# A change to a kernel

A Trainium2 kernel in raw Bass. Each change is traced through the code before it is run; then its result is given, and at the end why.

## The inputs

From the reference program:

~~~python
kernel_name = 'mk_prb_d1_jaxref_r8_455eb1'
~~~

The reference program's inputs, by name, type and shape:

~~~text
L0_attn_hidden_states: float32 [1, 1024, 512]
L0_attn_in_proj_w: float32 [18560, 512]
L0_attn_conv_w: float32 [10240, 1, 4]
L0_attn_conv_b: float32 [10240]
L0_attn_dt_bias: float32 [128]
L0_attn_A_log: float32 [128]
L0_attn_D: float32 [128]
L0_attn_norm_w: float32 [8192]
L0_attn_out_proj_w: float32 [512, 8192]
L0_ffn_c1_w: float32 [16, 512]
L0_ffn_c2_w: float32 [1792, 16]
L0_ffn_w1: float32 [1792, 512]
L0_ffn_w2t: float32 [1792, 512]
~~~

## The kernel

This version passes the check below. Parts that the changes do not touch are left out, as marked.

~~~python
from contextlib import ExitStack
import concourse.bass as bass
from concourse import mybir
F32 = mybir.dt.float32
BF16 = mybir.dt.bfloat16
F32R = mybir.dt.float32r
ALU = mybir.AluOpType
ACT = mybir.ActivationFunctionType
AX = mybir.AxisListType
P = 128
L = 1024
HID = 512
KT = HID // P
NH = 128
HD = 64
DIN = NH * HD
G = 8
N = 128
CW = 4
HG = NH // G
GC = HG * HD
XT = GC // P
WT = XT + 2
HALVES = 2
TH = L // HALVES
CH = TH // P
# ... lines 27 to 30 left out
RANK = 16
FT = INTER // P
NBT = P // BLK
# ... lines 34 to 39 stand in the diff
PARTS = 3
PAIRS = P // 2
SEG = PAIRS + PARTS * HG
ROWS = SEG + PARTS
FAR = -1.0e30
UNITS = HALVES * G
CELLS = UNITS * CH
PIECES = 4
AHEAD = 3
ORDER = [("x", 2), ("x", 3), ("z", 0), ("x", 4),
# ... lines 50 to 52 left out
TILES = len(ORDER)
PLACES = [[0, 1, 2, 3], [4, 5, 6, 7, 8], [9, 10, 11, 12], [13, 14, 15, 16, 17]]
def bc(ap, axis, shape):
    return ap.unsqueeze(axis).broadcast_to(shape)
def build(nc, hidden, wp, wdt, cw, cb, dt_bias, a_log, d_skip, norm_w, wout, c1, c2, w1, w2, out):
    sets = ExitStack()
    with sets:
        def sb(ctx, name, shape, dt=F32):
            return ctx.enter_context(nc.sbuf_tensor(name, shape, dt))
        def pb(ctx, name, shape, dt=F32):
            return ctx.enter_context(nc.psum_tensor(name, shape, dt))
        def sem(name):
            return sets.enter_context(nc.semaphore(name))
        cs_dram = nc.dram_tensor("cs_scratch", [PARTS, NH, L], BF16, kind="Internal").ap()
# ... lines 67 to 75 stand in the diff
        wxs = sb(sets, "wxs", [P, AHEAD, KT, P])
        cws = sb(sets, "cws", [P, G, WT, CW])
        cbs = sb(sets, "cbs", [P, G, WT])
        nws = sb(sets, "nws", [P, G, XT])
        dch = sb(sets, "dch", [P, G, XT])
        wxp = sb(sets, "wxp", [P, 2, 2, KT, P], F32R)
        segl = sb(sets, "segl", [ROWS, 2, CH, P], BF16)
        segr = sb(sets, "segr", [ROWS, HG, P], BF16)
        d_w = [sem(f"d_w{b}") for b in range(AHEAD)]
# ... lines 85 to 96 stand in the diff
        def _(sp):
            first[0](sp)
            second[0](sp)
        @block.tensor
        def _(pe):
            first[1](pe)
            second[1](pe)
        @block.scalar
        def _(act):
            first[2](act)
            second[2](act)
        @block.gpsimd
        def _(pool):
            first[3](pool)
            second[3](pool)
        @block.vector
        def _(dve):
            first[4](dve)
# ... lines 115 to 126 stand in the diff
        dtb = sb(ctx, "dtb", [P, NH])
        aneg = sb(ctx, "aneg", [P, NH])
        stats = sb(ctx, "stats", [P, NT, 6])
        mv = sb(ctx, "mv", [P, NT, 2])
        rstd = sb(ctx, "rstd", [P, NT])
        xn = sb(ctx, "xn", [P, 2, HID])
# ... lines 133 to 162 left out
        s_part = sem("p_part")
        s_split = sem("p_split")
# ... lines 165 to 182 left out
        s_mt, s_mc, s_in, s_hm, s_hh, s_hl = sem("p_mt"), sem("p_mc"), sem("p_in"), sem("p_hm"), sem("p_hh"), sem("p_hl")
        s_o, s_add = sem("p_o"), sem("p_add")
        inner = banks[0]
# ... lines 186 to 191 stand in the diff
            return (xnz if t < CH else xn1)[:, :, (t % CH) * P:(t % CH + 1) * P]
        def total(t):
            return banks[1 + t % CH // 2][:, (t % 2) * HID:(t % 2 + 1) * HID]
# ... lines 195 to 203 left out
        def halfbank(n):
            return inner[:, (n % 2) * TH:(n % 2 + 1) * TH]
        def sync(sp):
# ... lines 207 to 213 left out
            sp.dma_start(dtb[:], bc(dt_bias, 0, [P, NH])).then_inc(s_wdt, 16)
            sp.dma_start(aneg[:], bc(a_log, 0, [P, NH])).then_inc(s_wdt, 16)
            sp.dma_start(cws[:].rearrange("p g t k -> p g (t k)"), cw).then_inc(d_const, 16)
            sp.dma_start(cbs[:], cb).then_inc(d_const, 16)
            sp.dma_start(nws[:], norm_w).then_inc(d_const, 16)
            for e in range(2):
                sp.dma_start(dch[e * HD:(e + 1) * HD], d_skip[e].unsqueeze(0).broadcast_to([HD, G, XT])
                             ).then_inc(d_const, 16)
# ... lines 222 to 227 stand in the diff
                sp.dma_start(wxs[:, k], wp[0, k]).then_inc(d_w[k], 16)
            sp.wait_ge(w_lo, CREDIT + 1)
            sp.dma_start(wxs[:, 0], wp[0, AHEAD]).then_inc(d_w[0], 16)
            sp.wait_ge(s_add, NT)
            sp.dma_start(rest_dram, rest[:].rearrange("p c n -> p (c n)")).then_inc(d_rest, 16)
        def gpsimd(pool):
            def low(i):
                pool.wait_ge(s_hi, i + 1)
                pool.tensor_tensor(wxp[:, i % 2, 1], wxs[:, i % AHEAD], wxp[:, i % 2, 0], ALU.subtract).then_inc(s_lo, 1)
# ... lines 237 to 263 left out
            pool.affine_select(out=segr[:], in_=segr[:], compare_op=ALU.is_ge, fill=FAR, base=0,
                               pattern=[[0, HG], [1, P]], channel_multiplier=-2).then_inc(s_mask, 1)
            pool.wait_ge(s_mask, 4)
            pool.affine_select(out=segl[:], in_=segl[:], compare_op=ALU.is_ge, fill=0.0, base=1,
                               pattern=[[0, 2], [0, CH], [-1, P]], channel_multiplier=2).then_inc(s_stage, 1)
            pool.wait_ge(s_stage, 1)
            pool.memset(segr[PAIRS:], 0.0).then_inc(s_stage, 1)
            pool.wait_ge(s_stage, 2)
            pool.memset(segl[PAIRS:], 1.0).then_inc(s_mask, 1)
# ... lines 273 to 282 stand in the diff
                                   base=-PAIRS - m * HG, pattern=[[-1, HG], [0, P]],
                                   channel_multiplier=1).then_inc(s_mask, 1)
            for n in range(STEPS):
                low_hidden(n)
# ... lines 287 to 292 stand in the diff
                    pool.tensor_copy(v[:].rearrange("p c (g e t) -> p (c g) e t", g=G, e=2),
                                     cs[:].rearrange("p c (g t e) -> p (c g) e t", g=G, e=2)).then_inc(s_perm, 1)
                if n == PERM + 5:
# ... lines 296 to 310 left out
        def scalar(act):
# ... lines 312 to 338 left out
            for half in range(HALVES):
                for c in range(CH):
                    t = half * CH + c
                    act.wait_ge(s_xt, t + 1)
                    act.activation(normed(t),
                                   banks[t % 2][:, 0:HID].rearrange("p (k c) -> p k c", k=KT),
                                   ACT.Copy).then_inc(s_xnT, 1)
# ... lines 346 to 352 stand in the diff
                act.activation(tT[:, half * TH:(half + 1) * TH], banks[3][0:RANK, half * TH:(half + 1) * TH],
                               ACT.Copy).then_inc(s_rc, 1)
            copy_mask(0)
            for n in range(STEPS):
                high_hidden(n)
                high(item2(n))
                if n + 1 < STEPS:
# ... lines 360 to 365 stand in the diff
                    act.wait_ge(s_sp, 1)
                    act.activation(av[:], av[:], ACT.Exp).then_inc(s_dact, 1)
# ... lines 368 to 399 left out
        def vector(dve):
# ... lines 401 to 431 left out
            def steps_one(n):
# ... lines 433 to 442 left out
                if 2 <= n < 6:
                    dve.wait_ge(s_v, 5)
                    two = slice(2 * n - 4, 2 * n - 2)
# ... lines 446 to 520 left out
        def tensor(pe):
# ... lines 522 to 530 left out
            def inward(n):
                half, i = n // FT, item1(n)
                pe.wait_ge(s_lo, i + 1)
                if n % FT == 0:
                    pe.wait_ge(s_split, half + 1)
                if n >= 2:
# ... lines 537 to 543 stand in the diff
                pe.wait_ge(s_pick, n + 1)
                if n:
# ... lines 546 to 631 left out
            for k in range(2):
                pe.wait_ge(w_lo, CREDIT + k + 1)
# ... lines 634 to 661 stand in the diff
        nhalf = sb(ctx, "nhalf", [P, 1])
# ... lines 663 to 682 stand in the diff
        def done(n):
            return n + CREDIT
        def place(q):
            u = q // CH
            return u, u // G, u % G, q % CH
        def tiles_of(q):
            u, _, _, c = place(q)
            if u + 1 == UNITS:
                return []
            return [(u + 1) * TILES + n for n in PLACES[c]]
        def tile(k):
            u = k // TILES
            kind, j = ORDER[k % TILES]
            return u, u // G, u % G, kind, j
        def convs(k):
            return k // TILES * WT + CONVS[k % TILES]
        def gates(k):
            return k - convs(k)
        def fresh(q):
# ... lines 702 to 708 stand in the diff
        def tokens(q):
            c = q % CH
            return slice(c * P, (c + 1) * P)
        def bank(k):
            return tb[:, (k % 2) * TH:(k % 2 + 1) * TH]
        def sync(sp):
            def load_tile(k):
                if k < UNITS * TILES:
                    u, _, g, _, _ = tile(k)
                    sp.wait_ge(w_lo, done(k - AHEAD + 1))
                    sp.dma_start(wxs[:, k % AHEAD], wp[g, k % TILES]).then_inc(d_w[k % AHEAD], 16)
            def load_tab(u):
                half, g = u // G, u % G
                sp.wait_ge(s_add, done((u - 1) * CH))
                sp.dma_start(tab[:, u % 2].rearrange("p a c h -> p (a c h)"), tab_dram[half, g]
                             ).then_inc(d_tab[u % 2], 16)
                for m in range(PARTS):
                    sp.dma_start(segl[PAIRS + m * HG:PAIRS + (m + 1) * HG, u % 2],
                                 cs_dram[m, g * HG:(g + 1) * HG, half * TH:(half + 1) * TH].rearrange(
# ... lines 728 to 740 stand in the diff
                sp.wait_ge(acc_d, done(q + 1))
                sp.dma_start(out[t * P:(t + 1) * P, :], acc[:, c, :]).then_inc(d_out, 16)
            def renew(q):
                c = q % CH
                sp.wait_ge(d_rest, 16)
                sp.wait_ge(d_out, 16 * (c + 1))
# ... lines 747 to 753 stand in the diff
            for q in range(CELLS):
# ... lines 755 to 770 stand in the diff
            sp.wait_ge(d_out, 16 * NT)
            sp.wait_ge(d_spill, 16 * G)
        def tensor(pe):
# ... lines 774 to 780 stand in the diff
                        pe.wait_ge(conv_d, done(convs(k - 1)))
# ... lines 782 to 790 stand in the diff
                if fresh(q):
                    pe.sem_inc(yo_mm, 1)
                    return
                if c == 0:
                    pe.wait_ge(d_state_in, 16 * (g + 1))
                    pe.wait_ge(silu_d, done(u * WT + XT + 1))
                else:
                    pe.wait_ge(s_add, done(q))
# ... lines 799 to 805 stand in the diff
                if dead(q):
                    pe.sem_inc(st_mm, 1)
                    return
                pe.wait_ge(x_dec, done(q + 1))
                pe.wait_ge(g_cp, done(q + 1))
                pe.wait_ge(e_b, done(q + 1))
# ... lines 812 to 815 left out
            def turn_x(q):
                u, _, _, c = place(q)
# ... lines 818 to 824 left out
            def diagonal(q):
# ... lines 826 to 828 left out
                for h in range(HG):
                    part = slice(h % 2 * HD, (h % 2 + 1) * HD)
# ... lines 831 to 840 left out
            def segment_a(q):
                u, _, _, c = place(q)
# ... lines 843 to 848 left out
            def segment_b(q):
                pe.wait_ge(e_a, done(q + 1))
                segment(q, 1)
            def gram(q):
                u, _, _, c = place(q)
                pe.wait_ge(u3_d, done(q))
                if c == 0:
                    pe.wait_ge(silu_d, done((u + 1) * WT))
# ... lines 857 to 868 stand in the diff
                pe.matmul(Y[:, 2 * P:2 * P + 1], ys[:], one[:], start=True, stop=True).then_inc(q_mm, 1)
            for k in range(TILES):
# ... lines 871 to 883 left out
            for q in range(CELLS):
                ks = tiles_of(q)
                more = q + 1 < CELLS
# ... lines 887 to 902 left out
                for k in ks[4:]:
                    project(k)
                if more:
                    into_state(q + 1)
# ... lines 907 to 913 stand in the diff
                if q < CELLS:
                    _, half, g, c = place(q)
                    t0 = (half * CH + c) * P
                    act.wait_ge(sb_mm, done(q))
                    act.dma_start(segr[SEG:], cs_dram[:, g * HG:(g + 1) * HG, t0:t0 + P]).then_inc(d_cs, 16)
# ... lines 919 to 934 stand in the diff
                    act.wait_ge(t_mm, done(k - 1))
                    act.activation(wxp[:, k % 2, 0], wxs[:, k % AHEAD], ACT.Copy).then_inc(w_hi, 1)
            def tap(k):
                _, _, g, _, j = tile(k)
                n = convs(k)
                act.wait_ge(t_mm, done(k + 1))
                act.wait_ge(silu_d, done(n + 1 - CB))
                act.activation(conv[:, n % CB], bank(k), ACT.Identity, scale=cws[:, g, j, CW - 1:CW],
                               bias=cbs[:, g, j:j + 1]).then_inc(tap_d, 1)
            def gate(k):
                u, _, _, _, j = tile(k)
# ... lines 946 to 949 left out
            def leave_bank(k):
                if tile(k)[3] == "x":
                    tap(k)
                else:
                    gate(k)
                high(k + 2)
            def silu(k):
                u, _, _, kind, j = tile(k)
                if kind == "x":
# ... lines 959 to 962 left out
                    if n % WT == 0:
                        act.wait_ge(y_d, done((u - 1) * CH))
                    act.activation(xT[u % 2][:, j, :], conv[:, n % CB], ACT.Silu).then_inc(silu_d, 1)
            def exp_a(q):
                act.wait_ge(sa_mm, done(q + 1))
                act.wait_ge(yd_mm, done(q))
                act.activation(M[:, 0:HG // 2].rearrange("p h t -> p (h t)"), X[:], ACT.Exp).then_inc(e_a, 1)
# ... lines 970 to 990 stand in the diff
                if k == 15:
                    exp_b(0)
                    load_row(1)
# ... lines 994 to 1021 stand in the diff
                load_row(q + 2)
                for k in ks[2:3]:
                    leave_bank(k)
                for k in ks[1:2]:
# ... lines 1026 to 1038 stand in the diff
                    pool.wait_ge(w_hi, done(k + 1))
                    pool.tensor_tensor(wxp[:, k % 2, 1], wxs[:, k % AHEAD], wxp[:, k % 2, 0],
                                       ALU.subtract).then_inc(w_lo, 1)
            def combine(g):
                pool.wait_ge(conv_d, done((g + 1) * WT))
                pool.tensor_tensor(before[:, :, 0:2], halo[:, g, :, 1:], bc(cws[:, g, :, 1], 2, [P, WT, 2]),
                                   ALU.mult).then_inc(halo_step, 1)
                pool.tensor_tensor(before[:, :, 2], halo[:, g, :, 2], cws[:, g, :, 2], ALU.mult).then_inc(halo_step, 1)
                pool.wait_ge(halo_step, done(4 * g + 2))
                pool.tensor_tensor(halo[:, g], halo[:, g], bc(cws[:, g, :, 0], 2, [P, WT, CW - 1]),
                                   ALU.mult).then_inc(halo_step, 1)
                pool.wait_ge(halo_step, done(4 * g + 3))
# ... lines 1051 to 1056 stand in the diff
                pool.tensor_tensor(rn[:, q % 2:q % 2 + 1], var[:, q % 2:q % 2 + 1], nhalf[:], ALU.pow).then_inc(y_rn, 1)
            pool.wait_ge(left, 1)
            pool.memset(one[:], 1.0).then_inc(built, 1)
# ... lines 1060 to 1076 stand in the diff
                u, half, g, kind, j = tile(k)
                if kind == "z":
                    return
                n = convs(k)
                dve.wait_ge(tap_d, done(n + 1))
                if half == 0:
                    dve.tensor_copy(halo[:, g, j, :], bank(k)[:, TH - (CW - 1):])
# ... lines 1084 to 1094 left out
            def heads(ap):
                return ap.rearrange("p (h d) -> p h d", h=HG)
            def scale_state(q):
                u, half, g, c = place(q)
                if fresh(q) or dead(q):
                    return
                if c == 0:
# ... lines 1102 to 1113 stand in the diff
                    return
# ... lines 1115 to 1148 stand in the diff
                dve.tensor_tensor(ya[:].rearrange("p t i -> p (t i)"), Y[:], ya[:].rearrange("p t i -> p (t i)"),
                                  ALU.add).then_inc(u3_d, 1)
            def gate(q):
                u, _, _, c = place(q)
                if c == 0:
                    dve.wait_ge(z_d, done((u + 1) * XT))
                dve.wait_ge(u3_d, done(q + 1))
                g = gT[u % 2][:, :, tokens(q)]
                dve.tensor_tensor(g, ya[:], g, ALU.mult).then_inc(y_d, 1)
            def scale_x(q):
                u, _, _, c = place(q)
# ... lines 1160 to 1174 left out
            def weigh(q, n):
                dve.wait_ge(e_b if n else e_a, done(q + 1))
                dve.wait_ge(g_cp, done(q + 1))
                hs = slice(n * (HG // 2), (n + 1) * (HG // 2))
                last = dve.scalar_tensor_tensor(out=M[:, hs], in0=M[:, hs], scalar=1.0,
                                                in1=bc(gb[:, 0, :], 1, [P, HG // 2, P]), op0=ALU.min, op1=ALU.mult)
                if n:
                    last.then_inc(m_mul, 1)
# ... lines 1183 to 1189 stand in the diff
                                  ALU.mult, ALU.add).then_inc(r_v, 1)
            def add_out(q):
                _, half, g, c = place(q)
                if half == 1 and g == 0:
                    dve.wait_ge(d_acc_in, 16 * (c + 1))
                dve.wait_ge(o_mm, done(q + 1))
                dve.wait_ge(y_rn, done(q + 1))
# ... lines 1197 to 1207 left out
            scale_x(1)
            for q in range(CELLS):
                ks = tiles_of(q)
# ... lines 1211 to 1225 stand in the diff
                for k in ks[3:4]:
                    convolve(k)
                if more:
                    weigh(q + 1, 1)
                variance(q)
                for k in ks[4:]:
# ... lines 1232 to 1238 left out
def kernel(**inputs):
# ... lines 1240 to 1254 left out
    wp = np.stack([(wx if kind == "x" else wz)[:, j] for kind, j in ORDER], axis=1)
# ... lines 1256 to 1278 left out
~~~

## The check

Each version is built for the chip and then run in the instruction-level simulator with its race detector on. The run must end, and the outputs must be finite and agree with the reference within bounds. A version can fail by a data race, a semaphore race, a deadlock, NaN or inf, wrong values, a read of memory that it has not written, or a refusal by the build. The simulator fills memory that was never written with NaN and refuses most reads of bytes that still belong to an earlier tile.

## Change 1, to the kernel above

~~~diff
--- before.py
+++ after.py
@@ -34,6 +34,7 @@
 STEPS = 2 * FT
 CUM = 8
 PERM = 16
+OUTW = 12
 TABS = 3
 CREDIT = 8
 CB = 4
@@ -67,9 +68,14 @@
         ecs_dram = nc.dram_tensor("ecs_scratch", [NT, G, 2, XT, P], F32, kind="Internal").ap()
         tab_dram = nc.dram_tensor("tab_scratch", [HALVES, G, P, TABS * CH * HG], F32, kind="Internal").ap()
         state_dram = nc.dram_tensor("state_scratch", [G, P, GC], F32, kind="Internal").ap()
+        xn_dram = nc.dram_tensor("xn_scratch", [P, 2, KT, TH], F32, kind="Internal").ap()
+        whi_dram = nc.dram_tensor("whi_scratch", [G, P, XT, HID], F32, kind="Internal").ap()
+        wlo_dram = nc.dram_tensor("wlo_scratch", [G, P, XT, HID], F32, kind="Internal").ap()
         rest_dram = nc.dram_tensor("rest_scratch", [P, CH * HID], F32, kind="Internal").ap()
         acc = sb(sets, "acc", [P, CH, HID])
-        xnp = sb(sets, "xnp", [P, HALVES, 2, KT, TH], F32R)
+        xnp = sb(sets, "xnp", [P, 2, KT, TH], F32R)
+        stage = sb(sets, "stage", [P, HID])
+        stagh = sb(sets, "stagh", [P, HID], F32R)
         ident = sb(sets, "ident", [P, P])
         upper = sb(sets, "upper", [P, 2, P])
         epsc = sb(sets, "epsc", [P, 1])
@@ -85,12 +91,15 @@
         d_const = sem("d_const")
         d_saved, d_rest, left = sem("d_saved"), sem("d_rest"), sem("left")
         w_hi, w_lo, t_mm = sem("w_hi"), sem("w_lo"), sem("t_mm")
+        d_raw, st_sc, st_hi, st_lo = sem("d_raw"), sem("st_sc"), sem("st_hi"), sem("st_lo")
+        d_st = sem("d_st")
         banks = [pb(sets, f"bank{i}", [P, 1024]) for i in range(4)]
+        shared = (stage, stagh, wout, whi_dram, wlo_dram, xn_dram, d_raw, st_sc, st_hi, st_lo, d_st)
         first = prologue(nc, sb, sem, banks, xnp, acc, ident, upper, epsc, hidden, wdt, dt_bias, a_log, c1, c2, w1, w2,
                          cs_dram, ecs_dram, tab_dram, rest_dram, wp, wxs, wxp, segl, segr, d_w, cw, cb, norm_w, d_skip,
-                         cws, cbs, nws, dch, d_const, d_saved, d_rest, left, w_hi, w_lo, t_mm)
-        second = scan(nc, sb, sem, banks, wxs, wxp, segl, segr, d_w, xnp, acc, ident, upper, epsc, wp, wout, cws, cbs, nws,
-                      dch, d_const, d_saved, d_rest, left, w_hi, w_lo, t_mm, cs_dram, ecs_dram, tab_dram, rest_dram,
+                         cws, cbs, nws, dch, d_const, d_saved, d_rest, left, w_hi, w_lo, t_mm, shared)
+        second = scan(nc, sb, sem, banks, wxs, wxp, segl, segr, d_w, xnp, acc, ident, upper, epsc, wp, cws, cbs, nws,
+                      dch, d_const, d_saved, d_rest, left, w_hi, w_lo, t_mm, shared, cs_dram, ecs_dram, tab_dram, rest_dram,
                       state_dram, out)
         block = sets.enter_context(nc.Block())
         @block.sync
@@ -115,12 +124,14 @@
             second[4](dve)
 def prologue(nc, sb, sem, banks, xnp, acc, ident, upper, epsc, hidden, wdt, dt_bias, a_log, c1, c2, w1, w2,
              cs_dram, ecs_dram, tab_dram, rest_dram, wp, wxs, wxp, segl, segr, d_w, cw, cb, norm_w, d_skip,
-             cws, cbs, nws, dch, d_const, d_saved, d_rest, left, w_hi, w_lo, t_mm):
+             cws, cbs, nws, dch, d_const, d_saved, d_rest, left, w_hi, w_lo, t_mm, shared):
+    stage, stagh, wout, whi_dram, wlo_dram, xn_dram, d_raw, st_sc, st_hi, st_lo, d_st = shared
     with ExitStack() as ctx:
         xnz = sb(ctx, "xnz", [P, KT, TH])
         xn1 = sb(ctx, "xn1", [P, KT, TH])
         hm = sb(ctx, "hm", [P, 2, TH])
         rest = sb(ctx, "rest", [P, CH, HID])
+        xnq = sb(ctx, "xnq", [P, 2, KT, TH], F32R)
         c1s = sb(ctx, "c1s", [P, KT, RANK])
         c2s = sb(ctx, "c2s", [RANK, INTER])
         wdts = sb(ctx, "wdts", [P, KT, NH])
@@ -186,6 +197,8 @@
         gates = banks[3][:, 0:TH]
         turned = banks[3][:, TH:TH + TH // 2].bitcast(BF16)
         spare = banks[3][:, TH + TH // 2:]
+        def split(half):
+            return xnq if half else xnp
         def residual(t):
             return acc[:, t, :] if t < CH else rest[:, t - CH, :]
         def normed(t):
@@ -222,6 +235,19 @@
             for i in range(AHEAD, 2 * STEPS):
                 sp.wait_ge(s_lo, i - AHEAD + 1)
                 sp.dma_start(wxs[:, i % AHEAD], source(i)).then_inc(d_f[i % AHEAD], 16)
+                if i == 12:
+                    sp.wait_ge(s_split, 2)
+                    sp.dma_start(xn_dram, xnq[:].bitcast(F32)).then_inc(d_saved, 16)
+                if i == 2 * OUTW:
+                    sp.dma_start(stage[:], wout[0][:, 0]).then_inc(d_raw, 16)
+                n = i // 2 - OUTW - 2
+                if 0 <= n < XT and i % 2 == 0:
+                    sp.wait_ge(st_lo, n + 1)
+                    sp.dma_start(whi_dram[0][:, n], stagh[:].bitcast(F32)).then_inc(d_st, 16)
+                    sp.dma_start(wlo_dram[0][:, n], stage[:]).then_inc(d_st, 16)
+                if 0 <= n < XT - 1 and i % 2 == 1:
+                    sp.wait_ge(d_st, 32 * (n + 1))
+                    sp.dma_start(stage[:], wout[0][:, n + 1]).then_inc(d_raw, 16)
             for k in range(AHEAD):
                 last = max(i for i in range(2 * STEPS) if i % AHEAD == k)
                 sp.wait_ge(s_lo, last + 1)
@@ -273,10 +299,10 @@
             pool.wait_ge(s_mask, 5)
             low(0)
             pool.wait_ge(s_part, 1)
-            pool.tensor_tensor(xnp[:, 0, 1], xnz[:], xnp[:, 0, 0], ALU.subtract).then_inc(s_split, 1)
+            pool.tensor_tensor(xnp[:, 1], xnz[:], xnp[:, 0], ALU.subtract).then_inc(s_split, 1)
             low(1)
             pool.wait_ge(s_part, 2)
-            pool.tensor_tensor(xnp[:, 1, 1], xn1[:], xnp[:, 1, 0], ALU.subtract).then_inc(s_split, 1)
+            pool.tensor_tensor(xnq[:, 1], xn1[:], xnq[:, 0], ALU.subtract).then_inc(s_split, 1)
             for m in range(PARTS):
                 pool.wait_ge(s_mask, 5 + m)
                 pool.affine_select(out=segr[:], in_=segr[:], compare_op=ALU.not_equal, fill=-1.0,
@@ -287,6 +313,9 @@
                 low(item2(n))
                 if n + 2 < STEPS:
                     low(item1(n + 2))
+                if OUTW <= n < OUTW + XT:
+                    pool.wait_ge(st_hi, n - OUTW + 1)
+                    pool.tensor_tensor(stage[:].bitcast(F32R), stage[:], stagh[:], ALU.subtract).then_inc(st_lo, 1)
                 if n == PERM:
                     pool.wait_ge(s_cs, 3 * NT)
                     pool.wait_ge(s_csm, NT)
@@ -346,7 +375,7 @@
                 act.wait_ge(s_xnT, CH * (half + 1))
                 if half == 0:
                     high(0)
-                act.activation(xnp[:, half, 0], (xn1 if half else xnz)[:], ACT.Copy).then_inc(s_part, 1)
+                act.activation(split(half)[:, 0], (xn1 if half else xnz)[:], ACT.Copy).then_inc(s_part, 1)
             high(1)
             for half in range(2):
                 act.wait_ge(s_r, half + 1)
@@ -360,6 +389,11 @@
                     copy_mask(n + 1)
                 if n + 2 < STEPS:
                     high(item1(n + 2))
+                if OUTW <= n < OUTW + XT:
+                    act.wait_ge(d_raw, 16 * (n - OUTW + 1))
+                    act.activation(stage[:], stage[:], ACT.Copy, scale=nws[:, 0, n - OUTW:n - OUTW + 1]).then_inc(st_sc, 1)
+                    act.wait_ge(st_sc, n - OUTW + 1)
+                    act.activation(stagh[:], stage[:], ACT.Copy).then_inc(st_hi, 1)
                 if n == 0:
                     act.wait_ge(s_wdt, 48)
                     act.activation(aneg[:], aneg[:], ACT.Exp).then_inc(s_dact, 1)
@@ -537,7 +571,7 @@
                     pe.wait_ge(s_hm, n - 1)
                 for kk in range(KT):
                     for a, b in ((0, 0), (0, 1), (1, 0)):
-                        last = pe.matmul(halfbank(n), wxp[:, i % 2, a, kk, :], xnp[:, half, b, kk, :],
+                        last = pe.matmul(halfbank(n), wxp[:, i % 2, a, kk, :], split(half)[:, b, kk, :],
                                          start=kk == 0 and a + b == 0, stop=kk == KT - 1 and a == 1)
                 last.then_inc(s_in, 1)
             def turn(n):
@@ -634,28 +668,31 @@
                 pe.wait_ge(s_hm, STEPS - 1 + k)
                 for kk in range(KT):
                     for a, b in ((0, 0), (0, 1), (1, 0)):
-                        last = pe.matmul(halfbank(k), wxp[:, k % 2, a, kk, :], xnp[:, 0, b, kk, :],
+                        last = pe.matmul(halfbank(k), wxp[:, k % 2, a, kk, :], xnp[:, b, kk, :],
                                          start=kk == 0 and a + b == 0, stop=kk == KT - 1 and a == 1)
                 last.then_inc(t_mm, 1)
         return sync, tensor, scalar, gpsimd, vector
-def scan(nc, sb, sem, banks, wxs, wxp, segl, segr, d_w, xnp, acc, ident, upper, epsc, wp, wout, cws, cbs, nws,
-         dch, d_const, d_saved, d_rest, left, w_hi, w_lo, t_mm, cs_dram, ecs_dram, tab_dram, rest_dram,
+def scan(nc, sb, sem, banks, wxs, wxp, segl, segr, d_w, xnp, acc, ident, upper, epsc, wp, cws, cbs, nws,
+         dch, d_const, d_saved, d_rest, left, w_hi, w_lo, t_mm, shared, cs_dram, ecs_dram, tab_dram, rest_dram,
          state_dram, out):
+    stage, stagh, wout, whi_dram, wlo_dram, xn_dram, d_raw, st_sc, st_hi, st_lo, d_st = shared
     with ExitStack() as ctx:
         xT = [sb(ctx, f"xT{p}", [P, WT, TH]) for p in range(2)]
         gT = [sb(ctx, f"gT{p}", [P, XT, TH]) for p in range(2)]
-        wos = sb(ctx, "wos", [P, XT, HID])
+        wosh = sb(ctx, "wosh", [P, XT, HID], F32R)
+        wosl = sb(ctx, "wosl", [P, XT, HID], F32R)
         conv = sb(ctx, "conv", [P, CB, TH])
         halo = sb(ctx, "halo", [P, G, WT, CW - 1])
         before = sb(ctx, "before", [P, WT, CW - 1])
         tab = sb(ctx, "tab", [P, 2, TABS, CH, HG])
         M = sb(ctx, "M", [P, HG, P])
-        S = sb(ctx, "S", [P, 2, GC])
+        S = sb(ctx, "S", [P, GC])
         xdt = sb(ctx, "xdt", [P, 2, GC])
         xdec = sb(ctx, "xdec", [P, GC])
-        ecs = sb(ctx, "ecs", [P, 2, XT, P])
+        ecs = sb(ctx, "ecs", [P, XT, P])
+        yh = sb(ctx, "yh", [P, XT, P], F32R)
+        yl = sb(ctx, "yl", [P, XT, P], F32R)
         ya = sb(ctx, "ya", [P, XT, P])
-        ysq = sb(ctx, "ysq", [P, XT, P])
         ys = sb(ctx, "ys", [P, P])
         gb = sb(ctx, "gb", [P, 2, P])
         one = sb(ctx, "one", [P, 1])
@@ -663,20 +700,23 @@
         var = sb(ctx, "var", [P, 2])
         rn = sb(ctx, "rn", [P, 2])
         d_cs, d_state_in, d_spill = (sem(x) for x in ("d_cs", "d_state_in", "d_spill"))
-        d_wo = [sem(f"d_wo{n}") for n in range(PIECES)]
+        d_wh = [sem(f"d_wh{n}") for n in range(PIECES)]
+        d_wl = [sem(f"d_wl{n}") for n in range(PIECES)]
+        d_xn = [sem(f"d_xn{n}") for n in range(KT)]
+        xn_free = sem("xn_free")
         d_out, d_acc_in = sem("d_out"), sem("d_acc_in")
-        d_ecs = [sem(f"d_ecs{p}") for p in range(2)]
+        d_ecs = sem("d_ecs")
         d_tab = [sem(f"d_tab{p}") for p in range(2)]
         built = sem("built")
         tap_d, conv_step, conv_d, silu_d, z_d = (
             sem(x) for x in ("tap_d", "conv_step", "conv_d", "silu_d", "z_d"))
         yo_mm, st_mm, xt_mm, yd_mm, sa_mm, sb_mm, g_mm, o_mm, q_mm = (
             sem(x) for x in ("yo_mm", "st_mm", "xt_mm", "yd_mm", "sa_mm", "sb_mm", "g_mm", "o_mm", "q_mm"))
-        e_a, e_b, y_sq, wo_n = (sem(x) for x in ("e_a", "e_b", "y_sq", "wo_n"))
+        e_a, e_b, y_sq, y_hi, y_lo = (sem(x) for x in ("e_a", "e_b", "y_sq", "y_hi", "y_lo"))
         s_mul, s_add, u1_d, u2_d, u3_d, y_d, x_dt, x_dec, g_cp, m_mul, y_s, r_v, acc_d = (
             sem(x) for x in ("s_mul", "s_add", "u1_d", "u2_d", "u3_d", "y_d", "x_dt", "x_dec", "g_cp", "m_mul",
                              "y_s", "r_v", "acc_d"))
-        y_rn = sem("y_rn")
+        y_rn, skip_d = sem("y_rn"), sem("skip_d")
         halo_step, halo_d = sem("halo_step"), sem("halo_d")
         tb, X, Y, Z = banks
         CONVS = [sum(kind == "x" for kind, _ in ORDER[:n]) for n in range(TILES + 1)]
@@ -702,7 +742,14 @@
             _, half, _, c = place(q)
             return half == 0 and c == 0
         def spreads(q):
-            return sum(not fresh(p) for p in range(q % 2, q + 1, 2))
+            return sum(not fresh(p) for p in range(q + 1))
+        def squares(q):
+            return xdt[:, q % 2].rearrange("p (t i) -> p t i", t=XT)
+        def slices(q):
+            u, half, g, c = place(q)
+            if half or g + 1 == G:
+                return []
+            return [(g + 1) * XT + 2 * c + r for r in range(2)]
         def dead(q):
             _, half, _, c = place(q)
             return half == HALVES - 1 and c == CH - 1
@@ -728,13 +775,27 @@
                                      "h (c t) -> h c t", c=CH)).then_inc(d_tab[u % 2], 16)
             def spill(u):
                 sp.wait_ge(s_add, done((u + 1) * CH))
-                sp.dma_start(state_dram[u % G], S[:, 0]).then_inc(d_spill, 16)
+                sp.dma_start(state_dram[u % G], S[:]).then_inc(d_spill, 16)
             def load_state(u):
                 q = u * CH
-                sp.wait_ge(yo_mm, done(q - 1))
-                sp.wait_ge(s_add, done(q - 1))
+                sp.wait_ge(yo_mm, done(q))
+                sp.wait_ge(s_add, done(q))
                 sp.wait_ge(d_spill, 16 * G)
-                sp.dma_start(S[:, 0], state_dram[u % G]).then_inc(d_state_in, 16)
+                sp.dma_start(S[:], state_dram[u % G]).then_inc(d_state_in, 16)
+            def fetch(n):
+                sp.wait_ge(d_st, 32 * n)
+                sp.dma_start(stage[:], wout[n // XT][:, n % XT]).then_inc(d_raw, 16)
+            def keep(n):
+                sp.wait_ge(st_lo, n + 1)
+                sp.dma_start(whi_dram[n // XT][:, n % XT], stagh[:].bitcast(F32)).then_inc(d_st, 16)
+                sp.dma_start(wlo_dram[n // XT][:, n % XT], stage[:]).then_inc(d_st, 16)
+            def other_half():
+                for kk in range(KT):
+                    if kk < KT - 1:
+                        sp.wait_ge(xn_free, kk + 1)
+                    else:
+                        sp.wait_ge(t_mm, done(G * TILES))
+                    sp.dma_start(xnp[:, :, kk].bitcast(F32), xn_dram[:, :, kk]).then_inc(d_xn[kk], 16)
             def leave(q):
                 _, half, _, c = place(q)
                 t = half * CH + c
@@ -747,7 +808,7 @@
                 sp.dma_start(acc[:, c, :], rest_dram[:, c * HID:(c + 1) * HID]).then_inc(d_acc_in, 16)
             load_tile(AHEAD + 1)
             sp.wait_ge(left, 1)
-            sp.wait_ge(d_saved, 16 * (2 + HALVES))
+            sp.wait_ge(d_saved, 16 * (3 + HALVES))
             load_tab(0)
             for k in range(AHEAD + 2, TILES + AHEAD):
                 load_tile(k)
@@ -755,16 +816,24 @@
                 u, half, g, c = place(q)
                 if c == 1 and u + 1 < UNITS:
                     load_tab(u + 1)
-                if c == CH - 2 and half and g + 1 < G:
-                    load_state(u + 1)
                 if c == CH - 1 and half == 0:
                     spill(u)
-                    if g == G - 1:
-                        load_state(u + 1)
+                if c == CH - 1 and u + 1 < UNITS and u + 1 >= G:
+                    load_state(u + 1)
                 if q >= 2 and (q - 2) // CH == G - 1:
                     renew(q - 2)
+                two = slices(q)
+                if two:
+                    fetch(two[0])
                 for i, k in enumerate(tiles_of(q)):
                     load_tile(k + AHEAD)
+                    if two and i == 1:
+                        keep(two[0])
+                        fetch(two[1])
+                    if two and i == 3:
+                        keep(two[1])
+                if G * TILES - 1 in tiles_of(q):
+                    other_half()
                 if q and (q - 1) // CH % G == G - 1:
                     leave(q - 1)
             leave(CELLS - 1)
@@ -774,7 +843,6 @@
             for s in (yo_mm, st_mm, xt_mm, yd_mm, sa_mm, sb_mm, g_mm, o_mm, q_mm):
                 pe.sem_inc(s, CREDIT)
             def project(k):
-                _, half, _, _, _ = tile(k)
                 pe.wait_ge(w_lo, done(k + 1))
                 if k >= 2:
                     if tile(k - 2)[3] == "x":
@@ -782,9 +850,13 @@
                     else:
                         pe.wait_ge(z_d, done(gates(k - 1)))
                 for kk in range(KT):
+                    if k == G * TILES:
+                        pe.wait_ge(d_xn[kk], 16)
                     for a, b in ((0, 0), (0, 1), (1, 0)):
-                        last = pe.matmul(bank(k), wxp[:, k % 2, a, kk, :], xnp[:, half, b, kk, :],
+                        last = pe.matmul(bank(k), wxp[:, k % 2, a, kk, :], xnp[:, b, kk, :],
                                          start=kk == 0 and a + b == 0, stop=kk == KT - 1 and a == 1)
+                    if k == G * TILES - 1 and kk < KT - 1:
+                        last.then_inc(xn_free, 1)
                 last.then_inc(t_mm, 1)
             def from_state(q):
                 u, half, g, c = place(q)
@@ -799,7 +871,7 @@
                 pe.wait_ge(x_dt, done(q + 1))
                 pe.wait_ge(x_dec, done(q + 1))
                 for t in range(XT):
-                    last = pe.matmul(Z[:, t * P:(t + 1) * P], S[:, q % 2, t * P:(t + 1) * P], xT[u % 2][:, 1, tokens(q)],
+                    last = pe.matmul(Z[:, t * P:(t + 1) * P], S[:, t * P:(t + 1) * P], xT[u % 2][:, 1, tokens(q)],
                                      start=True, stop=True)
                 last.then_inc(yo_mm, 1)
             def into_state(q):
@@ -857,12 +929,25 @@
                 pe.matmul(Y[:, 0:P], xT[u % 2][:, 0, tokens(q)], xT[u % 2][:, 1, tokens(q)], start=True, stop=True)
                 pe.transpose(Y[:, P:2 * P], xT[u % 2][:, 0, tokens(q)], ident[:]).then_inc(g_mm, 1)
             def project_out(q):
-                u, _, _, _ = place(q)
-                pe.wait_ge(y_d, done(q + 1))
+                u, _, _, c = place(q)
+                y_out = Y[:, 512:512 + HID]
+                def low_weights():
+                    for t in range(XT):
+                        pe.wait_ge(d_wl[t * PIECES // XT], 16 * (u + 1))
+                        last = pe.matmul(y_out, yh[:, t, :], wosl[:, t, :], start=False, stop=c == 0 and t == XT - 1)
+                    return last
+                pe.wait_ge(y_hi, done(q + 1))
                 for t in range(XT):
-                    pe.wait_ge(wo_n, done(u * XT + t + 1))
-                    last = pe.matmul(Y[:, 512:512 + HID], gT[u % 2][:, t, tokens(q)], wos[:, t, :],
-                                     start=t == 0, stop=t == XT - 1)
+                    pe.wait_ge(d_wh[t * PIECES // XT], 16 * (u + 1))
+                    pe.matmul(y_out, yh[:, t, :], wosh[:, t, :], start=t == 0, stop=False)
+                if c:
+                    low_weights()
+                pe.wait_ge(y_lo, done(q + 1))
+                for t in range(XT):
+                    last = pe.matmul(y_out, yl[:, t, :], wosh[:, t, :],
+                                     start=False, stop=c > 0 and t == XT - 1)
+                if c == 0:
+                    last = low_weights()
                 last.then_inc(o_mm, 1)
             def square_sum(q):
                 pe.wait_ge(y_s, done(q + 1))
@@ -907,7 +992,7 @@
                 if q + 2 < CELLS:
                     turn_x(q + 2)
         def scalar(act):
-            for s in (tap_d, silu_d, z_d, e_a, e_b, y_sq, wo_n):
+            for s in (tap_d, silu_d, z_d, e_a, e_b, y_sq, y_hi, skip_d):
                 act.sem_inc(s, CREDIT)
             act.wait_ge(d_const, 16 * 5)
             def load_row(q):
@@ -919,16 +1004,26 @@
             def load_ecs(q):
                 if q < CELLS and not fresh(q):
                     _, half, g, c = place(q)
-                    act.wait_ge(u1_d, done(q - 1))
+                    act.wait_ge(u2_d, done(q))
                     for e in range(2):
-                        act.dma_start(ecs[e * HD:(e + 1) * HD, q % 2].rearrange("p t i -> p (t i)"),
+                        act.dma_start(ecs[e * HD:(e + 1) * HD].rearrange("p t i -> p (t i)"),
                                       bc(ecs_dram[half * CH + c, g, e].rearrange("t i -> (t i)"), 0, [HD, XT * P])
-                                      ).then_inc(d_ecs[q % 2], 16)
-            def load_out(u):
+                                      ).then_inc(d_ecs, 16)
+            def load_high(u):
                 act.wait_ge(o_mm, done(u * CH))
+                act.wait_ge(d_st, 32 * XT * min(u + 1, G))
                 for n in range(PIECES):
                     part = slice(n * XT // PIECES, (n + 1) * XT // PIECES)
-                    act.dma_start(wos[:, part], wout[u % G][:, part]).then_inc(d_wo[n], 16)
+                    act.dma_start(wosh[:, part].bitcast(F32), whi_dram[u % G][:, part]).then_inc(d_wh[n], 16)
+            def load_low(u):
+                for n in range(PIECES):
+                    part = slice(n * XT // PIECES, (n + 1) * XT // PIECES)
+                    act.dma_start(wosl[:, part].bitcast(F32), wlo_dram[u % G][:, part]).then_inc(d_wl[n], 16)
+            def refine(n):
+                act.wait_ge(d_raw, 16 * (n + 1))
+                act.activation(stage[:], stage[:], ACT.Copy, scale=nws[:, n // XT, n % XT:n % XT + 1]).then_inc(st_sc, 1)
+                act.wait_ge(st_sc, n + 1)
+                act.activation(stagh[:], stage[:], ACT.Copy).then_inc(st_hi, 1)
             def high(k):
                 if k < UNITS * TILES:
                     act.wait_ge(d_w[k % AHEAD], 16 * (k // AHEAD + 1))
@@ -970,21 +1065,26 @@
             def exp_b(q):
                 act.wait_ge(sb_mm, done(q + 1))
                 act.activation(M[:, HG // 2:].rearrange("p h t -> p (h t)"), X[:], ACT.Exp).then_inc(e_b, 1)
+            def skip(q):
+                u, _, g, c = place(q)
+                act.wait_ge(y_d, done(q))
+                if c == 0:
+                    act.wait_ge(silu_d, done(u * WT + XT))
+                for t in range(XT):
+                    last = act.activation(ya[:, t, :], xT[u % 2][:, 2 + t, tokens(q)], ACT.Copy, scale=dch[:, g, t:t + 1])
+                last.then_inc(skip_d, 1)
             def square(q):
                 u, _, _, _ = place(q)
                 act.wait_ge(y_d, done(q + 1))
                 act.wait_ge(y_s, done(q))
-                act.activation(ysq[:], gT[u % 2][:, :, tokens(q)], ACT.Square).then_inc(y_sq, 1)
-            def norm_out(u, n):
-                act.wait_ge(d_wo[n], 16 * (u + 1))
-                for t in range(n * XT // PIECES, (n + 1) * XT // PIECES):
-                    act.activation(wos[:, t, :], wos[:, t, :], ACT.Copy, scale=nws[:, u % G, t:t + 1]).then_inc(wo_n, 1)
+                act.activation(squares(q), gT[u % 2][:, :, tokens(q)], ACT.Square).then_inc(y_sq, 1)
+            def high_y(q):
+                u, _, _, _ = place(q)
+                act.wait_ge(y_d, done(q + 1))
+                act.wait_ge(o_mm, done(q))
+                act.activation(yh[:], gT[u % 2][:, :, tokens(q)], ACT.Copy).then_inc(y_hi, 1)
             act.wait_ge(left, 1)
-            act.wait_ge(d_saved, 16 * (2 + HALVES))
-            load_row(0)
-            load_ecs(0)
-            load_ecs(1)
-            load_out(0)
+            act.wait_ge(d_saved, 16 * (3 + HALVES))
             for k in range(TILES):
                 if k == 10:
                     exp_a(0)
@@ -994,28 +1094,38 @@
                 leave_bank(k)
                 if k:
                     silu(k - 1)
-            for n in range(PIECES):
-                norm_out(0, n)
+                if k == 1:
+                    load_row(0)
+                if k == 3:
+                    load_high(0)
+                if k == 4:
+                    load_low(0)
+            skip(0)
+            load_ecs(1)
             for q in range(CELLS):
                 ks = tiles_of(q)
                 more = q + 1 < CELLS
+                two = slices(q)
                 fill = q % CH == 0 and q > 0
-                if fill:
-                    load_out(q // CH)
-                load_ecs(q + 2)
                 for k in tiles_of(q - 1)[3:] if q else []:
                     silu(k)
-                for n, k in enumerate(ks[0:2]):
+                if fill:
+                    load_high(q // CH)
+                for k in ks[0:1]:
                     leave_bank(k)
-                    if fill:
-                        norm_out(q // CH, n)
+                if q and more:
+                    load_ecs(q + 1)
+                if fill:
+                    load_low(q // CH)
+                for k in ks[1:2]:
+                    leave_bank(k)
                 for k in ks[0:1]:
                     silu(k)
-                if fill:
-                    for n in range(2 if ks else 0, PIECES):
-                        norm_out(q // CH, n)
+                if two:
+                    refine(two[0])
                 if more:
                     exp_a(q + 1)
+                high_y(q)
                 square(q)
                 if more:
                     exp_b(q + 1)
@@ -1026,13 +1136,17 @@
                     silu(k)
                 for k in ks[3:4]:
                     leave_bank(k)
+                if two:
+                    refine(two[1])
+                if more:
+                    skip(q + 1)
                 for k in ks[2:3]:
                     silu(k)
                 for k in ks[4:]:
                     leave_bank(k)
         def gpsimd(pool):
             pool.wait_ge(d_const, 16 * 5)
-            for s in (y_rn, halo_step, halo_d):
+            for s in (u2_d, y_lo, y_rn, halo_step, halo_d):
                 pool.sem_inc(s, CREDIT)
             def low(k):
                 if k < UNITS * TILES:
@@ -1051,6 +1165,21 @@
                 pool.tensor_tensor(halo[:, g, :, 0:2], halo[:, g, :, 0:2], before[:, :, 0:2], ALU.add).then_inc(halo_step, 1)
                 pool.wait_ge(halo_step, done(4 * g + 4))
                 pool.tensor_tensor(halo[:, g, :, 0], halo[:, g, :, 0], before[:, :, 2], ALU.add).then_inc(halo_d, 1)
+            def join(q):
+                pool.wait_ge(u1_d, done(q + 1))
+                pool.wait_ge(skip_d, done(q + 1))
+                if fresh(q):
+                    pool.sem_inc(u2_d, 1)
+                else:
+                    pool.tensor_tensor(ya[:], ya[:], ecs[:], ALU.add).then_inc(u2_d, 1)
+            def low_y(q):
+                u, _, _, _ = place(q)
+                pool.wait_ge(y_hi, done(q + 1))
+                pool.wait_ge(o_mm, done(q))
+                pool.tensor_tensor(yl[:], gT[u % 2][:, :, tokens(q)], yh[:], ALU.subtract).then_inc(y_lo, 1)
+            def rest_of(n):
+                pool.wait_ge(st_hi, n + 1)
+                pool.tensor_tensor(stage[:].bitcast(F32R), stage[:], stagh[:], ALU.subtract).then_inc(st_lo, 1)
             def rnorm(q):
                 pool.wait_ge(r_v, done(q + 1))
                 pool.wait_ge(acc_d, done(q - 1))
@@ -1060,17 +1189,28 @@
             pool.memset(nhalf[:], -0.5).then_inc(built, 1)
             for k in range(TILES):
                 low(k + 2)
+            join(0)
             for q in range(CELLS):
-                for k in tiles_of(q)[:4]:
+                two = slices(q)
+                for k in tiles_of(q)[:2]:
+                    low(k + 2)
+                if two:
+                    rest_of(two[0])
+                low_y(q)
+                for k in tiles_of(q)[2:4]:
                     low(k + 2)
                 rnorm(q)
+                if two:
+                    rest_of(two[1])
+                if q + 1 < CELLS:
+                    join(q + 1)
                 u, half, g, c = place(q)
                 if c == 0 and half == 0:
                     combine(g)
                 for k in tiles_of(q)[4:]:
                     low(k + 2)
         def vector(dve):
-            for s in (conv_step, conv_d, s_mul, s_add, u1_d, u2_d, u3_d, y_d, x_dt, x_dec, g_cp, m_mul, y_s, r_v, acc_d):
+            for s in (conv_step, conv_d, s_mul, s_add, u1_d, u3_d, y_d, x_dt, x_dec, g_cp, m_mul, y_s, r_v, acc_d):
                 dve.sem_inc(s, CREDIT)
             dve.wait_ge(d_const, 16 * 5)
             def convolve(k):
@@ -1102,12 +1242,10 @@
                     dve.wait_ge(d_state_in, 16 * (g + 1))
                 else:
                     dve.wait_ge(s_add, done(q))
-                if half == 0 and c == 1 and g:
-                    dve.wait_ge(d_spill, 16 * g)
-                dve.wait_ge(yo_mm, done(q))
-                dve.tensor_tensor(heads(S[:, (q + 1) % 2]), heads(S[:, q % 2]), bc(tab[:, u % 2, 2, c], 2, [P, HG, HD]),
-                                  ALU.mult).then_inc(s_mul, 1)
+                dve.wait_ge(yo_mm, done(q + 1))
+                dve.tensor_tensor(heads(S), heads(S), bc(tab[:, u % 2, 2, c], 2, [P, HG, HD]), ALU.mult).then_inc(s_mul, 1)
             def add_state(q):
+                _, _, g, _ = place(q)
                 if dead(q):
                     dve.sem_inc(s_mul, 1)
                     dve.sem_inc(s_add, 1)
@@ -1115,34 +1253,21 @@
                 dve.wait_ge(st_mm, done(q + 1))
                 if fresh(q):
                     dve.wait_ge(yo_mm, done(q))
+                    if g:
+                        dve.wait_ge(d_spill, 16 * g)
                     dve.sem_inc(s_mul, 1)
-                    dve.tensor_copy(S[:, (q + 1) % 2], X[:]).then_inc(s_add, 1)
+                    dve.tensor_copy(S[:], X[:]).then_inc(s_add, 1)
                 else:
                     dve.wait_ge(s_mul, done(q + 1))
-                    dve.tensor_tensor(S[:, (q + 1) % 2], X[:], S[:, (q + 1) % 2], ALU.add).then_inc(s_add, 1)
+                    dve.tensor_tensor(S[:], X[:], S[:], ALU.add).then_inc(s_add, 1)
             def decay_off(q):
                 if fresh(q):
                     dve.sem_inc(u1_d, 1)
                     return
                 dve.wait_ge(yo_mm, done(q + 1))
-                dve.wait_ge(d_ecs[q % 2], 32 * spreads(q))
-                dve.wait_ge(y_d, done(q))
-                dve.tensor_tensor(ya[:].rearrange("p t i -> p (t i)"), Z[:],
-                                  ecs[:, q % 2].rearrange("p t i -> p (t i)"), ALU.mult).then_inc(u1_d, 1)
-            def skip(q):
-                u, _, g, c = place(q)
-                if c == 0:
-                    dve.wait_ge(silu_d, done(u * WT + XT))
-                dve.wait_ge(u1_d, done(q + 1))
-                dve.wait_ge(y_d, done(q))
-                for t in range(XT):
-                    x = xT[u % 2][:, 2 + t, tokens(q)]
-                    if fresh(q):
-                        last = dve.tensor_scalar(ya[:, t, :], x, dch[:, g, t:t + 1], None, ALU.mult)
-                    else:
-                        last = dve.scalar_tensor_tensor(out=ya[:, t, :], in0=x, scalar=dch[:, g, t:t + 1], in1=ya[:, t, :],
-                                                        op0=ALU.mult, op1=ALU.add)
-                last.then_inc(u2_d, 1)
+                dve.wait_ge(d_ecs, 32 * spreads(q))
+                past = ecs[:].rearrange("p t i -> p (t i)")
+                dve.tensor_tensor(past, Z[:], past, ALU.mult).then_inc(u1_d, 1)
             def add_diagonal(q):
                 dve.wait_ge(yd_mm, done(q + 1))
                 dve.wait_ge(u2_d, done(q + 1))
@@ -1183,7 +1308,7 @@
             def sum_tiles(q):
                 dve.wait_ge(y_sq, done(q + 1))
                 dve.wait_ge(q_mm, done(q))
-                dve.tensor_reduce(ys[:], ysq[:].rearrange("p t i -> p i t"), AX.X, ALU.add).then_inc(y_s, 1)
+                dve.tensor_reduce(ys[:], squares(q).rearrange("p t i -> p i t"), AX.X, ALU.add).then_inc(y_s, 1)
             def variance(q):
                 dve.wait_ge(q_mm, done(q + 1))
                 dve.tensor_scalar(var[:, q % 2:q % 2 + 1], Y[:, 2 * P:2 * P + 1], 1.0 / GC, EPS,
@@ -1211,15 +1336,13 @@
                 more = q + 1 < CELLS
                 for k in ks[0:2]:
                     convolve(k)
-                skip(q)
                 add_diagonal(q)
                 gate(q)
-                if more:
-                    scale_state(q + 1)
                 for k in ks[2:3]:
                     convolve(k)
                 if more:
                     decay_off(q + 1)
+                    scale_state(q + 1)
                     take_gram(q + 1)
                     weigh(q + 1, 0)
                 sum_tiles(q)
~~~

### Trace

1. Hunks in order.
   - Constant `OUTW`. DRAM scratch `xn_dram`, `whi_dram`, `wlo_dram`. `xnp` halved; `stage`, `stagh` added; semaphores `d_raw`, `st_sc`, `st_hi`, `st_lo`, `d_st`.
   - Prologue: `xnq` holds half 1 and is saved at `i == 12`. Eight `wout[0]` slices pass through `stage` on sync, scalar and gpsimd.
   - Scan buffers: `wos` becomes `wosh`/`wosl`; `S` and `ecs` become single; `ysq` becomes `xdt[:, q % 2]`; `yh`, `yl` added.
   - Scan sync: `fetch`, `keep`, `other_half`, new `load_state` timing.
   - Tensor: `xn_free`, `d_xn`, three-product `project_out`.
   - Scalar: `skip`, `high_y`, `refine`, loads moved. Gpsimd: `join`, `low_y`, `rest_of`. Vector: state updated in place, `skip` removed.

2. Scan space. Shared buffers change by -16384 + 2048 + 2048 = -12288 bytes. Scan buffers change by +16384 (wos) - 4096 (S) - 4096 (ecs) + 8192 (yh, yl) - 4096 (ysq) = +12288. The printed shapes sum to 52804 + 159824 = 212628 of about 212,800 bytes, the same as before. The prologue grows by 4096, and its total cannot be formed because tiles are left out.

3. Prologue staging order. Sync loads slice 0 at `i = 24`. At i=28 it waits `st_lo >= 1` and stores two pieces. At i=29 it waits `d_st >= 32` and loads slice 1. Scalar at n=12 waits `d_raw >= 16`, at n=13 waits 32, and at n=19 waits 128. Can the weight ring stall this? Step 12 needs items up to 27. Sync has issued item 27 before its wait at i=28, and gpsimd reaches the subtraction after `low(27)`. The last store is at i=42. No cycle appears, and `stage` is never reloaded before both stores land.

4. Operands of the new scalar work: `act.activation(stage[:], stage[:], ACT.Copy, scale=nws[:, 0, n - OUTW:n - OUTW + 1])`. Who writes `nws`, and what orders it? The writer is `sp.dma_start(nws[:], norm_w).then_inc(d_const, 16)`. The printed scalar wait is `act.wait_ge(d_const, 16 * 5)` at the head of the scan's `scalar`, and `first[2](act)` runs before `second[2](act)`. The new read is in the first function, so that wait comes after all eight reads.

5. Does another wait close it? Before the read come `d_raw >= 16` (the `stage` load) and `s_wdt >= 48` at n=0 (wdt, dt_bias, a_log). Neither is incremented by the `nws` transfer. The `d_raw` transfer sits behind it on the sync queue. By the Trainium skill's DMA page, transfers on one queue are not ordered in completion, and only the full count of a transfer's own semaphore shows that its data landed. Gpsimd and vector also carry their `d_const` waits in the scan, so no printed chain through them reaches step 12. Scalar prologue lines 312-338 and 368-399 are left out. Before the change no printed prologue line read `nws`, and the scan wait would have been redundant had one existed there. The read stays unordered on the printed lines.

6. Half 1 of xn. The store waits `s_split >= 2`, which follows `s_part >= 2`, so both parts of `xnq` are final. The scan waits `d_saved` at 80 on sync and scalar, and vector's first conv work follows `tap_d`. In `other_half`, pieces 0-2 wait `xn_free` 1, 2, 3 from `project(143)`, and piece 3 waits `t_mm` 152. `project(144)` waits each `d_xn[kk]`. This closes.

7. State in place. `scale_state(q)` waits `yo_mm` done(q+1), after the only matmul reader of S. A fresh `add_state` waits `d_spill >= 16 * g`: unit 1 needs 16, given by `spill(0)` in cell 3. `load_state(8)` waits `yo_mm` 40, `s_add` 40 and `d_spill` 128. Each DMA write of S is ordered.

8. `ecs` and `ya`. `load_ecs(1)` waits `u2_d` 9 from `join(0)`, whose `skip_d` comes from `skip(0)`, issued earlier. In-place `decay_off(q)` waits `32 * spreads(q)`: 32 for q=1, 96 for q=3, and 128 for q=5. `skip(q)` waits `y_d` done(q), so `gate(q-1)` has read `ya`.

9. Can `skip(q+1)` deadlock scalar at c=3? It needs eight silus of the next unit, while only tiles 0 to 14 have been activated. `take_gram` on vector needs all ten x tiles before `convolve` of tile 16, so the tenth is at most tile 15 and the eighth at most tile 13. Enough are done.

10. `squares(q)` overwrites `xdt[:, q % 2]`. `y_d` done(q+1) follows `yd_mm` done(q+1), so the diagonal has read it. `scale_x(1)` before the loop fits a later `scale_x(q + 2)`, behind `variance(q)`, whose wait for `q_mm` done(q+1) follows the wait of `square_sum(q)` for `y_s` done(q+1) from `sum_tiles(q)`; the call itself is left out.

11. `project_out`. It starts at t=0 only. The stop falls on the low-weight pass for c=0 and on the `yl` pass otherwise. `wosh` reloads wait `o_mm`. `load_high(1)` waits `d_st` 512, which is 16 slices times 32. The group owns Y[512:1024], one bank. This closes.

12. Slice pipeline in the scan: cell 0 takes slices 8 and 9, cell 27 takes 62 and 63. `fetch(8)` waits `d_st` 256, `refine(8)` waits `d_raw` 144, `keep(8)` waits `st_lo` 9. The next weight load is issued before each `keep`, so gpsimd and scalar can advance.

13. Weighing. The counts, in-place buffers and accumulation flags hold. One new access has no ordering in the printed lines: the prologue read of `nws` against its DMA write. The transfer would in practice have landed long before, so values would be right, but a race detector should report the pair. The remaining doubt is the left-out scalar lines, any ordering the detector grants to one DMA queue, and `heads(S)` being given a tensor handle. A data race on `nws` is the forecast.

Verdict before the run: it fails with a data race (chance of passing: 42 in 100).

### Result

The version passed the check.

## Why change 1 passed

A near version deadlocked:

~~~text
DeadlockException: Deadlock detected!
simulate(): machine quiescent with 8 timeline(s) still parked — deadlock:
  Core 0: PL waits for ACT, ACT waits for SP, SP waits for PL.
  Core 0: PL is stuck at I-17419 (TensorTensor, kernel.py:261): p_hi (Sem155) is 26 and must be >= 27. ACT I-13103 (Activation, kernel.py:348) would add 1, but comes 1 instruction after I-13102, where ACT is stuck; 29 more instructions would add to it.
  Core 0: ACT is stuck at I-13102 (EventSemaphore, just before kernel.py:348): p_f2 (Sem127) is 128 and must be >= 144. SP I-126 (DMACopy, kernel.py:237) would add 16, but comes 2 instructions after I-123, where SP is stuck; 9 more instructions would add to it.
[cut]
~~~

From that version to this one:

~~~diff
--- before.py
+++ after.py
@@ -239,13 +239,14 @@
                     sp.wait_ge(s_split, 2)
                     sp.dma_start(xn_dram, xnq[:].bitcast(F32)).then_inc(d_saved, 16)
-                n = i // 2 - OUTW
+                if i == 2 * OUTW:
+                    sp.dma_start(stage[:], wout[0][:, 0]).then_inc(d_raw, 16)
+                n = i // 2 - OUTW - 2
                 if 0 <= n < XT and i % 2 == 0:
-                    if n:
-                        sp.wait_ge(d_st, 32 * n)
-                    sp.dma_start(stage[:], wout[0][:, n]).then_inc(d_raw, 16)
-                if 0 <= n < XT and i % 2 == 1:
                     sp.wait_ge(st_lo, n + 1)
                     sp.dma_start(whi_dram[0][:, n], stagh[:].bitcast(F32)).then_inc(d_st, 16)
                     sp.dma_start(wlo_dram[0][:, n], stage[:]).then_inc(d_st, 16)
+                if 0 <= n < XT - 1 and i % 2 == 1:
+                    sp.wait_ge(d_st, 32 * (n + 1))
+                    sp.dma_start(stage[:], wout[0][:, n + 1]).then_inc(d_raw, 16)
             for k in range(AHEAD):
                 last = max(i for i in range(2 * STEPS) if i % AHEAD == k)
~~~

The easiest place to break is the prologue's `stage` pipeline, which shares the sync queue with the weight ring. Scalar and gpsimd reach their `OUTW` blocks only after the step's `high` and `low` calls.

In the near version sync loaded slice 0 at `i = 24` and waited `sp.wait_ge(st_lo, n + 1)` at `i = 25`, before issuing item 26. The message shows the ring. ACT needs `p_f2` 144, which is the ninth load on slot 2, item 26. PL needs `p_hi` 27, which is `low(26)`. SP waits for PL; its semaphore is not named, but I-123 is likely that `st_lo` wait.

The line `n = i // 2 - OUTW - 2` moves slice m's wait to `i = 28 + 2m`. Each iteration first issues its own `wxs` load, so item 28 is queued before `st_lo >= 1` is awaited, and item 30 before `st_lo >= 2`. The reload at odd `i` waits `d_st` at 32(n+1), so `stage` is not overwritten before both stores land.

The deciding rule comes from the code and the message: sync must not wait for a result that needs a weight load queued behind that wait.

On a chip. No chip run of this version is shown, and a pass in the simulator leaves that open.

The trace in hindsight. Step 5 went wrong: "The read stays unordered on the printed lines." It applied the warning about completion order without counting engines. The Trainium skill's DMA page says each engine's semaphore increment lands only after every earlier write from that engine, and that the failing case is a later transfer using fewer engines. `stage` is [128, 512]; its source slice matches the layout stored to `whi_dram`, so by the page it should use all 16 engines. It is queued after `sp.dma_start(nws[:], norm_w)` on the same queue. Scalar waits `d_raw >= 16` before reading `nws`, and only one `d_raw` transfer has then been issued, so each engine's share of `nws` has landed. Whether the detector uses this rule is not shown.

Step 13 repeats the error. Its doubt about `heads(S)` did not matter, as the build accepted it. Step 3 reached the right result: item 27 is indeed issued before the wait at `i = 28`. The message confirms the need for item 26; need for item 27 is not run.

To carry over. When a side transfer joins a queue that feeds a prefetch ring, check that each wait for its consumers stands after the ring loads those consumers need first. Before calling a read unordered because it waits on a later HWDGE transfer, count the engines that transfer uses.
